# A change to a kernel

A Trainium2 kernel in raw Bass. Each change is traced through the code before it is run; then its result is given, and at the end why.

## The inputs

From the reference program:

~~~python
kernel_name = 'mk_gps_d1_gnn_r8_c06a70'
~~~

The reference program's inputs, by name, type and shape:

~~~text
x: float32 [6250, 512]
src: int32 [100000]
dst: int32 [100000]
L0_gnn_W_src: float32 [512, 512]
L0_gnn_b_src: float32 [512]
L0_gnn_W_dst: float32 [512, 512]
L0_gnn_b_dst: float32 [512]
L0_gnn_W_val: float32 [512, 512]
L0_gnn_b_val: float32 [512]
L0_gnn_attn_l: float32 [8, 64]
L0_gnn_attn_r: float32 [8, 64]
L0_mix_W_qkv: float32 [512, 1536]
L0_mix_random_matrix: float32 [64, 32]
L0_mix_W_out: float32 [512, 512]
L0_mix_b_out: float32 [512]
L0_ffn_Wr: float32 [512, 8]
L0_ffn_W1: float32 [8, 512, 256]
L0_ffn_W2: float32 [8, 256, 512]
~~~

## The kernel

This version passes the check below. Parts that the changes do not touch are left out, as marked.

~~~python
from contextlib import ExitStack
import numpy as np
import concourse.bass as bass
from concourse import mybir
F32 = mybir.dt.float32
F32R = mybir.dt.float32r
I32 = mybir.dt.int32
U16 = mybir.dt.uint16
U32 = mybir.dt.uint32
BF16 = mybir.dt.bfloat16
ALU = mybir.AluOpType
ACT = mybir.ActivationFunctionType
AX = mybir.AxisListType
ENGINE = mybir.EngineType
P = 128
N, D, E = 6250, 512, 100000
H, HF = 8, 64
HD = 32
X, XF = 8, 256
KC = D // P
NT = -(-N // P)
NP = NT * P
CH = 16
CJ = -(-E // (P * CH))
ET = CH * CJ
EP = ET * P
CL = CJ * P
ST = ET + NT - 1
# ... lines 29 to 32 left out
U = 16
G = 8
HALF = (D + H) // 2
V = 4
SG = ST // G
SETUP_DMAS, WEIGHT_DMAS, EXPERT_DMAS = 9, 7, 6
assert NT % 4 == 1 and ST % U == 0 and SG % 2 == 0 and U % (2 * V) == 0 and NT % 2 == 1
SEMAPHORES = (
    "dst_scan_in", "dst_stepped", "el_idx", "el_in0", "el_in1", "el_kept", "el_stored",
# ... lines 42 to 59 stand in the diff
    with eng.Fori(peeled, n // u) as i:
        for j in range(u):
            body(i * u + j, j, i)
    for t in range(n // u * u, n):
        body(t, t % u, t // u)
def wait_past(eng, sem, t, lag):
    if not isinstance(t, int) or t >= lag:
        eng.wait_ge(sem, t + (1 - lag))
def not_last(t):
    return not (isinstance(t, int) and t == NT - 1)
def later(t, lag):
    return not isinstance(t, int) or t >= lag
def gps_layer(nc, x, src_cols, dst_cols, dst_rows, w_src, b_src, w_dst, b_dst, w_val, b_val, attn_l,
              attn_r, w_qk_t, w_v, r_mat, w_out, b_out, w_r, w_1, w_2, out):
    el_table = nc.dram_tensor("el_table", (NP, H), F32, kind="Internal").ap()
    v_table = nc.dram_tensor("v_table", (NP, D), F32, kind="Internal").ap()
# ... lines 76 to 78 left out
    def rows(dram, t):
        return dram[bass.ds(t * P, P), :]
    with ExitStack() as ctx:
# ... lines 82 to 89 left out
        zeros = sb("zeros", [1, D], BF16)
# ... lines 91 to 100 left out
        real_row = sb("real_row", [P, NT])
        mean_rstd = sb("mean_rstd", [P, NT * 2])
        small = sb("small", [P, 2])
        bo_all = sb("bo_all", [P, D])
        ARENA = 41480
        with nc.sbuf_tensor("arena", [P, ARENA], F32) as arena:
            pass
        hi_at, ph_a = (-(-at_ // 8) * 8 for at_ in (2 * CL + 2, 3 * CL + 4 + ET * H))
        with ExitStack() as early:
# ... lines 110 to 118 stand in the diff
        wr_at = 2 * KC * X * XF
        sb("wr_room", [P, KC * X])
        wr_r = sb("wr_r", [P, KC, 2 * X], F32R)
        xt_hi = sb("xt_hi", [P, 2, D], F32R)
        xt_lo = sb("xt_lo", [P, 2, D], F32R)
        ht_hi = sb("ht_hi", [P, 2, D], F32R)
        ht_lo = sb("ht_lo", [P, 2, D], F32R)
# ... lines 126 to 130 left out
        def at(off, *shape, dt=None):
            n = int(np.prod(shape))
            assert off + n <= ARENA, (off, shape)
            v = arena[:, off:off + n]
            if dt is not None:
                v = v.bitcast(dt)
            if len(shape) == 2:
                v = v.rearrange("p (a b) -> p a b", a=shape[0])
            elif len(shape) == 3:
                v = v.rearrange("p (a b c) -> p a b c", a=shape[0], b=shape[1])
            return v
        t_el = at(0, CL)
        t_pen = at(CL, CL + 1)
        t_run = at(2 * CL + 2, CL)
        q_feat = at(0, 2, NP)
        e_el = at(3 * CL + 4, ET, H)
        o = ph_a
        wv = at(o, KC, D); o += KC * D
# ... lines 149 to 174 stand in the diff
        s_w2 = at(o, KC, D); o += KC * D
        s_al = at(o, D); o += D
        s_ar = at(o, D); o += D
        s_bs = at(o, D); o += D
        s_bd = at(o, D); o += D
        s_tmp = at(o, KC, D); o += KC * D
        s_wqt = at(o, 8, D); o += 8 * D
# ... lines 182 to 188 left out
        xn2 = [xn, mv]
        xm = at(ph_a, 4, D)
        norm = [ex[:, 0, :], mv[:, 0:2 * P]]
        qn = [feat[:, 0:2 * P].rearrange("p (c t) -> p c t", c=2), ex[:, 1, :].rearrange("p (c t) -> p c t", c=2)]
# ... lines 193 to 216 left out
        row = at(ph_a + (ET + NT) * H, 12, P)
        o = ph_a + (ET + NT) * H + 12 * P
# ... lines 219 to 235 left out
        gb = sb("gb", [P, 8])
        gate = sb("gate", [P, 2, 8])
        e_m = at(2 * CL + 2, ET, H)
        dst_scan = at(2 * CL + 2, CL, dt=I32)
        el_er_flat = el_er[:].rearrange("p t a -> p (t a)")
        er_flat = er_parts[:].rearrange("p t i h -> p (t i h)")
        e_er_flat = at(ph_a, (ET + NT) * H)
# ... lines 243 to 248 stand in the diff
            if name not in sems:
                sems[name] = sem(name)
            return sems[name]
        gathered = [sem(f"rows_gathered{j}") for j in range(U)]
        for name in SEMAPHORES:
            s(name)
        block = ctx.enter_context(nc.Block())
        def apart(eng, sem_, value):
            if not isinstance(value, int):
                value = eng.to_reg(value)
                eng.wait_ge(s("p_set"), 1)
# ... lines 260 to 266 left out
        def looked_up(engine, table, t, n, top):
            return nc.values_load_multi_w_load_instructions(
                table[0:1, bass.ds(t, n)], engines=(engine,), min_val=0, max_val=top,
                skip_runtime_bounds_check_because="the tables count edge tiles and node tiles, whatever dst holds")[1]
        @block.sync
        def _(sp):
            for dst, src in ((ends_of[:, 0, :], src_cols), (ends_of[:, 1, :], dst_cols), (s_w, by_chunk(w_src)),
                             (s_w2, by_chunk(w_dst)), (s_al, bcast(attn_l)), (s_ar, bcast(attn_r)),
                             (s_bs, bcast(b_src)), (s_bd, bcast(b_dst)),
                             (s_last[0:NT - 1, :].bitcast(I32), dst_cols[P - 1:P, :].broadcast_to([NT - 1, ET]))):
                sp.dma_start(dst, src).then_inc(s("setup_in"), 16)
            def scores(t, j, r):
                wait_past(sp, s("sc_xn"), t, 4)
                sp.dma_start(x4[:, j, :], rows(x, t)).then_inc(s(f"st_x{j}"), 16)
# ... lines 281 to 293 stand in the diff
            sp.dma_start(wo, by_chunk(w_out)).then_inc(s("wo_in"), 16)
            def mix_store(t, j):
                sp.wait_ge(s("mx_out"), t + 1)
                sp.dma_start(rows(x_mix, t), xm[:, j, :]).then_inc(s(f"mx_st{j}"), 16)
            def mix(t, j, r):
                if later(t, 4):
                    sp.wait_ge(s(f"mx_st{j}"), r * 16)
                sp.dma_start(xm[:, j, :], rows(x, t)).then_inc(s(f"mx_x{j}"), 16)
                if later(t, 3):
                    mix_store(t - 3, (j + 1) % 4)
            turns(sp, mix, NT, 4)
            for t in range(NT - 3, NT):
                mix_store(t, t % 4)
            for c in range(CH):
                sp.dma_start(dst_scan[c * H:(c + 1) * H, :], dst_rows[c:c + 1, :].broadcast_to([H, CL]))\
                  .then_inc(s("dst_scan_in"), 16)
            for j in range(4):
                sp.wait_ge(s(f"mx_st{j}"), 16 * ((NT - 1 - j) // 4 + 1))
            sp.wait_ge(s("p_ready"), 1)
            w1_by = w1.rearrange("p c (e f) -> p c e f", e=X)
            for c in range(KC):
                sp.dma_start(w1_by[:, c], w_1[:, c * P:(c + 1) * P, :].rearrange("e p f -> p e f")).then_inc(s("experts_in"), 16)
            sp.dma_start(w2, w_2.rearrange("e (c p) n -> p (e c) n", p=P)).then_inc(s("experts_in"), 16)
            sp.dma_start(wr, by_chunk(w_r)).then_inc(s("experts_in"), 16)
            sp.wait_ge(s("fin_st0"), 16 * (NT // 2 + 1))
            sp.wait_ge(s("fin_st1"), 16 * (NT // 2))
            sp.wait_ge(s("step_mm"), ST)
            def store(t, j, r):
                sp.wait_ge(s("ex_out"), t + 1)
                sp.dma_start(rows(out, t), dx[:, j, :]).then_inc(s(f"ex_st{j}"), 16)
            def moe(t, j, r):
                wait_past(sp, s("ex_tp"), t, 2)
                sp.dma_start(da[:, j % 2, :], rows(agg, t)).then_inc(s(f"jn_a{j % 2}"), 16)
                if later(t, 4):
                    sp.wait_ge(s(f"ex_st{j}"), r * 16)
                sp.dma_start(dx[:, j, :], rows(x_mix, t)).then_inc(s(f"jn_b{j}"), 16)
                if later(t, 3):
                    store(t - 3, (j + 1) % 4, r)
            turns(sp, moe, NT, 4)
            for t in range(NT - 3, NT):
                store(t, t % 4, t // 4)
            for j in range(4):
                sp.wait_ge(s(f"ex_st{j}"), 16 * ((NT - 1 - j) // 4 + 1))
        @block.gpsimd
        def _(pool):
            kw = dict(allow_small_or_imprecise_dtypes=True)
            pool.memset(ident[:], 0.0).then_inc(s("p_set"), 1)
            pool.memset(ones[:], 1.0).then_inc(s("p_set"), 1)
            pool.memset(zeros[:], 0.0).then_inc(s("p_set"), 1)
            pool.wait_ge(s("p_set"), 1)
            pool.affine_select(out=ident[:], in_=ident[:], compare_op=ALU.not_equal, fill=1.0, base=0,
                               pattern=[[-1, P]], channel_multiplier=1).then_inc(s("p_set"), 1)
            pool.iota(col_no[:], [[1, P]], base=0, channel_multiplier=0, **kw).then_inc(s("p_set"), 1)
            pool.iota(thr[:], [[0, 1]], base=P, channel_multiplier=P, **kw).then_inc(s("p_set"), 1)
            pool.iota(s_io, [[1, ST]], base=0, channel_multiplier=0, **kw).then_inc(s("p_set"), 1)
            pool.iota(real_row[:], [[P, NT]], base=0, channel_multiplier=1, **kw).then_inc(s("p_row"), 1)
            pool.wait_ge(s("p_row"), 1)
            pool.tensor_scalar(real_row[:], real_row[:], float(N), None, ALU.is_lt).then_inc(s("p_set"), 1)
# ... lines 352 to 358 stand in the diff
                apart(pool, s("st_agg"), t + 1)
                pool.tensor_scalar(ag2[:, slot, 1:2], ag2[:, slot, 1:2], LN_EPS, None, ALU.add).then_inc(s("st_eps"), 1)
                pool.wait_ge(s("st_eps"), t + 1)
                pool.tensor_tensor(ag2[:, slot, 1:2], ag2[:, slot, 1:2], power[:], ALU.pow).then_inc(s("st_inv"), 1)
            turns(pool, deviation)
            pool.wait_ge(s("setup_in"), SETUP_DMAS * 16)
            pool.wait_ge(s("el_stored"), 16)
            def keep(t, slot, r):
                pool.wait_ge(s(f"el_in{slot}"), (r + 1) * (16 * CH))
                pool.tensor_copy(e_el_flat[:, bass.ds(t * P, P)], got_el[:, slot].rearrange("p c h -> p (c h)"))\
                    .then_inc(s("el_kept"), 1)
            def gather(t, slot, r):
                wait_past(pool, s("el_kept"), t, 2)
                pool.tensor_copy(idx_el[:, slot, :], ends_of[:, 0, bass.ds(t * CH, CH)])\
                    .then_inc(s("el_idx"), 1)
                apart(pool, s("el_idx"), t + 1)
                for c in range(CH):
                    pool.indirect_dma_start(got_el[:, slot, c, :], None, el_table,
                                            bass.IndirectOffsetOnAxis(ap=idx_el[:, slot, c:c + 1], axis=0))\
                        .then_inc(s(f"el_in{slot}"), 16)
                if later(t, 1):
                    keep(t - 1, 1 - slot, (r - 1 if slot == 0 else r))
            turns(pool, gather, CJ)
            keep(CJ - 1, (CJ - 1) % 2, (CJ - 1) // 2)
            for name, n in (("pj_st0", NT // 2 + 1), ("pj_st1", NT // 2)):
                pool.wait_ge(s(name), 16 * n)
            pool.wait_ge(s("ends_stepped"), ST // U)
            pool.wait_ge(s("p_ready"), 1)
            def values(t, j, r):
                if j % 8 == 0:
                    wait_past(pool, s("step_pv"), t, 9)
                    pool.tensor_copy(idx[:, j:j + 8], ends_step[:, 0, bass.ds(t, 8)]).then_inc(s("step_idx"), 1)
                    apart(pool, s("step_idx"), r * (U // 8) + (j // 8 + 1))
                if later(t, U):
                    apart(pool, s("step_pv"), t + (1 - U))
                pool.indirect_dma_start(vg[:, j, :], None, v_table,
                                        bass.IndirectOffsetOnAxis(ap=idx[:, j:j + 1], axis=0))\
                    .then_inc(gathered[j], 16)
            turns(pool, values, ST, U)
            def inverse(t, slot, r):
                apart(pool, s("jn_ag"), t + 1)
                wait_past(pool, s("ex_xn"), t, 1)
                pool.tensor_scalar(inv[:], ag[:, 1:2], LN_EPS, None, ALU.add).then_inc(s("jn_eps"), 1)
                pool.wait_ge(s("jn_eps"), t + 1)
                pool.tensor_tensor(inv[:], inv[:], power[:], ALU.pow).then_inc(s("jn_inv"), 1)
            turns(pool, inverse)
        @block.scalar
        def _(act):
            act.wait_ge(s("r_zeroed"), 1)
            for dst, src in ((r_diag[0:HF, 0:HD], r_mat), (r_diag[HF:P, HD:2 * HD], r_mat),
                             (s_wqt, by_chunk(w_qk_t)), (wv, by_chunk(w_val)), (wmv, by_chunk(w_v)),
                             (bv_all, bcast(b_val)), (bo_all[:], bcast(b_out))):
                act.dma_start(dst, src).then_inc(s("weights_in"), 16)
            act.wait_ge(s("fold_mm"), KC)
            for c in range(KC):
                act.activation(wqk[:, c, :], bank[c][:], ACT.Copy).then_inc(s("fold_out"), 1)
            def scores(t, slot, r):
                act.wait_ge(s("sc_tp"), t + 1)
                wait_past(act, s("sc_mm"), t, 2)
                act.activation(xt[:, slot, :], bank[slot][:], ACT.Copy).then_inc(s("sc_xt"), 1)
# ... lines 419 to 425 stand in the diff
                wait_past(act, s("pj_q"), t, 2)
                act.activation(xp_hi[:, slot, :], bank[slot][:], ACT.Copy).then_inc(s("pj_xhi"), 1)
            def features(t):
                act.wait_ge(s("pj_kmin"), t + 1)
                act.activation(ex[:], ex[:], ACT.Exp).then_inc(s("pj_kexp"), 1)
            def keep_q(t):
                act.wait_ge(s("pj_kv"), t + 1)
                act.activation(q_feat[:, :, bass.ds(t * P, P)], bank[5][:, 0:2 * P].rearrange("p (c t) -> p c t", c=2),
                               ACT.Copy).then_inc(s("pj_qf"), 1)
            def proj(t, slot, r):
# ... lines 436 to 443 stand in the diff
            def edge_ends(t):
                for i, k in enumerate(looked_up(ENGINE.Activation, k_tab, t * U, U, ET - 1)):
                    last = act.activation(ends_step[:, :, bass.ds(t * U + i, 1)], ends_of[:, :, bass.ds(k, 1)], ACT.Copy)
                last.then_inc(s("ends_stepped"), 1)
            act.wait_ge(s("tab_d"), 4)
            act.wait_ge(s("setup_in"), SETUP_DMAS * 16)
            proj_hi(0, 0)
            turns(act, proj)
            for t in range(NT, ST // U):
# ... lines 453 to 458 stand in the diff
            def mix(t, slot, r):
                act.wait_ge(s("mx_norm"), t + 1)
                wait_past(act, s("mx_qn"), t, 2)
                act.activation(norm[slot], bank[slot][:, 0:2 * P], ACT.Copy, bias=1e-6).then_inc(s("mx_n1"), 1)
            turns(act, mix)
            def keep_hot(g, slot):
                act.wait_ge(s("er_tp"), g + 1)
                wait_past(act, s("er_mm"), g, 2)
                act.activation(hot_t[:, slot, :], turned_hot[slot][:, 0:G * P], ACT.Copy).then_inc(s("er_hot_t"), 1)
            def keep_er(g, slot, places):
                act.wait_ge(s("er_summed"), g + 1)
                for i, k in enumerate(places):
                    last = act.activation(e_er_flat[:, bass.ds(k * H, H)], er_run[:, slot, :, 1 + i], ACT.Copy)
                last.then_inc(s("er_kept"), 1)
            def places_of(g):
                return looked_up(ENGINE.Activation, keep_tab, g * G, G, ET + NT - 1)
            def expand(g, slot, r):
                if later(g, 1):
                    keep_hot(g - 1, 1 - slot)
                if later(g, 3):
# ... lines 479 to 481 left out
            turns(act, expand, SG, peeled=2)
# ... lines 483 to 485 left out
            for g in range(-(-CJ // 4)):
                n = min(4, CJ - 4 * g)
                act.wait_ge(s("tp_el"), g + 1)
                act.activation(t_el[:, g * D:g * D + n * P], bank[g % 4][:, 0:n * P], ACT.Copy).then_inc(s("tp_el_out"), 1)
            act.wait_ge(s("scan_v"), 1)
            act.activation(t_pen[:, 1:CL], t_pen[:, 1:CL], ACT.Copy, scale=-BIG).then_inc(s("pen_ready"), 1)
            m_flat = e_m.rearrange("p k h -> p (k h)")
            for g in range(-(-CJ // 4)):
                n = min(4, CJ - 4 * g)
                act.wait_ge(s("tp_m"), g + 1)
                act.activation(m_flat[:, 4 * g * P:(4 * g + n) * P], bank[g % 4][:, 0:n * P], ACT.Copy).then_inc(s("tp_m_out"), 1)
            act.wait_ge(s("sm_diff"), 1)
            act.activation(e_el, e_el, ACT.Exp).then_inc(s("p_ready"), 1)
            def finish(t, slot, r):
                act.wait_ge(s("tile_sum"), t + 1)
                if later(t, 2):
                    act.wait_ge(s(f"fin_st{slot}"), r * 16)
                for i in range(2):
                    last = act.activation(fin[:, slot, i * HALF:(i + 1) * HALF], bank[i][:, 0:HALF], ACT.Copy)
                last.then_inc(s("tile_out"), 1)
                act.wait_ge(s("tile_out"), t + 1)
                act.dma_start(rows(agg, t), fin[:, slot, :]).then_inc(s(f"fin_st{slot}"), 16)
            turns(act, finish)
            act.wait_ge(s("step_mm"), ST)
            act.wait_ge(s("fin_st0"), 16 * (NT // 2 + 1))
            act.wait_ge(s("fin_st1"), 16 * (NT // 2))
            act.wait_ge(s("experts_in"), EXPERT_DMAS * 16)
            act.activation(wr_r[:, :, 0:X], wr, ACT.Copy).then_inc(s("w_hi"), 1)
            for hi, w in ((w1_hi, w1), (w2_hi, w2)):
                for c in range(4):
                    n = w.shape[1] // 4
                    act.activation(by_part(hi[c], n), w[:, c * n:(c + 1) * n], ACT.Copy).then_inc(s("w_hi"), 1)
            def x_hi(t, slot):
                act.wait_ge(s("ex_tp"), t + 1)
                if later(t, 2):
                    act.wait_ge(s("ex_hmm"), 4 * t - 4)
                act.activation(xt_hi[:, slot, :], bank[slot][:], ACT.Copy).then_inc(s("ex_xhi"), 1)
# ... lines 523 to 529 left out
            def h_hi(n, q):
                act.wait_ge(s("ex_htp"), n + 1)
                wait_past(act, s("ex_ymm"), n, 2)
                act.activation(ht_hi[:, q % 2, :], bank[4][:], ACT.Copy).then_inc(s("ex_hhi"), 1)
# ... lines 534 to 537 left out
            def moe(t, j, r):
                more = not_last(t)
                for q in range(4):
                    h_hi(t * 4 + q, q)
                    if q == 1 and more:
                        x_hi(t + 1, (j + 1) % 2)
                    if q < 2 or more:
                        gelu(t * 4 + (q + 2), q)
                    if q == 2 and more:
                        exps(t + 1)
# ... lines 548 to 554 stand in the diff
            dve.tensor_copy(s_last[0:R_, :], s_last[0:R_, :].bitcast(I32)).then_inc(s("v_set"), 1)
            dve.wait_ge(s("v_set"), 1)
            dve.tensor_scalar(s_d[0:R_, 0:ET], s_last[0:R_, :], thr[0:R_, :], None, ALU.is_lt).then_inc(s("v_set"), 1)
            dve.wait_ge(s("v_set"), 2)
            dve.tensor_reduce(small[0:R_, 0:1], s_d[0:R_, 0:ET], AX.X, ALU.add).then_inc(s("v_set"), 1)
            dve.wait_ge(s("v_set"), 3)
            dve.scalar_tensor_tensor(small[0:R_, 1:2], thr[0:R_, :], 1.0 / P, small[0:R_, 0:1], ALU.mult, ALU.add)\
                .then_inc(s("v_set"), 1)
            dve.wait_ge(s("v_set"), 4)
            dve.tensor_scalar(s_cnt[0:R_, :], s_io[0:R_, :], small[0:R_, 1:2], None, ALU.is_ge).then_inc(s("tab_begun"), 1)
            n = 0
            for w, a, b, lo in ((s_w, s_al, s_bs, 0), (s_w2, s_ar, s_bd, H)):
                for c in range(KC):
                    dve.tensor_tensor(s_tmp[:, c, :], w[:, c, :], a, ALU.mult).then_inc(s("fold_v"), 1)
                n += KC
                dve.wait_ge(s("fold_v"), n)
                dve.tensor_reduce(wlr[:, :, lo:lo + H], s_tmp.rearrange("p c (h f) -> p c h f", f=HF), AX.X, ALU.add)\
                    .then_inc(s("fold_v"), 1)
                n += 1
                dve.wait_ge(s("fold_v"), n)
                dve.tensor_tensor(s_tmp[:, 0, :], b, a, ALU.mult).then_inc(s("fold_v"), 1)
                n += 1
                dve.wait_ge(s("fold_v"), n)
                dve.tensor_reduce(blr[:, lo:lo + H], s_tmp[:, 0, :].rearrange("p (h f) -> p h f", f=HF), AX.X, ALU.add)\
                    .then_inc(s("fold_v"), 1)
                n += 1
                dve.wait_ge(s("fold_v"), n)
            dve.wait_ge(s("tab_mm"), 1)
# ... lines 583 to 585 left out
            dve.tensor_copy(s_d[0:1, ST // 2:ST], bank[5][0:1, 0:ST // 2]).then_inc(s("tab_d"), 1)
            dve.wait_ge(s("tab_d"), 1)
            dve.tensor_copy(d_tab[:], s_d[0:1, 0:ST])
            dve.tensor_tensor(s_tmp[0:1, 0:2, :].rearrange("o a b -> o (a b)")[:, 0:ST], s_io[0:1, :], s_d[0:1, 0:ST],
                              ALU.subtract).then_inc(s("tab_k"), 1)
            k_row = s_tmp[0:1, 0:2, :].rearrange("o a b -> o (a b)")[:, 0:ST]
            c_row = s_tmp[0:1, 2:4, :].rearrange("o a b -> o (a b)")[:, 0:ST]
            dve.wait_ge(s("tab_k"), 1)
            dve.tensor_scalar(c_row, k_row, 1.0 / CJ, 0.5 / CJ - 0.5, ALU.mult, ALU.add).then_inc(s("tab_k"), 1)
            dve.wait_ge(s("tab_k"), 2)
            dve.tensor_scalar(c_row, c_row, ROUND, -ROUND, ALU.add, ALU.add).then_inc(s("tab_k"), 1)
            dve.tensor_scalar(k_row, k_row, float(CH), None, ALU.mult).then_inc(s("tab_k"), 1)
            dve.wait_ge(s("tab_k"), 4)
            dve.scalar_tensor_tensor(k_row, c_row, float(1 - CH * CJ), k_row, ALU.mult, ALU.add).then_inc(s("tab_k"), 1)
            dve.tensor_tensor(s_cnt[0:1, 0:ST - 1], s_d[0:1, 1:ST], s_d[0:1, 0:ST - 1], ALU.subtract)
            dve.memset(s_cnt[0:1, ST - 1:ST], 0.0).then_inc(s("tab_d"), 1)
            dve.wait_ge(s("tab_k"), 5)
            dve.wait_ge(s("tab_d"), 2)
            dve.tensor_copy(k_tab[:], k_row)
            dve.scalar_tensor_tensor(c_row, s_d[0:1, 0:ST], float(ET), k_row, ALU.add, ALU.subtract).then_inc(s("tab_k"), 1)
            dve.wait_ge(s("tab_k"), 6)
            dve.tensor_tensor(c_row, c_row, s_cnt[0:1, :], ALU.mult).then_inc(s("tab_k"), 1)
            dve.wait_ge(s("tab_k"), 7)
            dve.tensor_tensor(keep_tab[:], c_row, k_row, ALU.add)
            dve.memset(s_cnt[0:1, ST - 1:ST], 1.0).then_inc(s("tab_d"), 1)
            dve.wait_ge(s("tab_d"), 3)
            dve.scalar_tensor_tensor(turn_tab[:], s_d[0:1, 0:ST], 1.0, s_cnt[0:1, :], ALU.add, ALU.mult)\
                .then_inc(s("tab_d"), 1)
            def normed(out_, in_, t):
                return dve.tensor_scalar(out_, in_, mean_rstd[:, bass.ds(t * 2, 1)], mean_rstd[:, bass.ds(t * 2 + 1, 1)],
                                         ALU.subtract, ALU.mult)
            def score_in(t, j):
                slot = j % 2
                dve.wait_ge(s("st_inv"), t + 1)
                dve.tensor_copy(mean_rstd[:, bass.ds(t * 2, 2)], ag2[:, slot, :])
                wait_past(dve, s("sc_tp"), t, 2)
                dve.tensor_scalar(xn2[slot], x4[:, j, :], ag2[:, slot, 0:1], ag2[:, slot, 1:2], ALU.subtract, ALU.mult)\
                    .then_inc(s("sc_xn"), 1)
            def score_out(t, slot):
                dve.wait_ge(s("sc_mm"), t + 1)
                dve.tensor_tensor(el_er_flat[:, bass.ds(t * 2 * H, 2 * H)], bank[2 + slot][:, 0:2 * H], blr, ALU.add).then_inc(s("sc_out"), 1)
            def scores(t, j, r):
                dve.wait_ge(s(f"st_x{j}"), (r + 1) * 16)
                wait_past(dve, s("st_agg"), t, 1)
                wait_past(dve, s("sc_xn"), t, 2)
                dve.bn_stats(bn[:], x4[:, j, :]).then_inc(s("st_seen"), 1)
                apart(dve, s("st_seen"), t + 1)
                dve.bn_aggr(ag2[:, j % 2, :], bn[:]).then_inc(s("st_agg"), 1)
                if later(t, 1):
                    score_in(t - 1, (j - 1) % 4)
                if later(t, 3):
                    score_out(t - 3, (j - 1) % 2)
            turns(dve, scores, NT, 4)
            score_in(NT - 1, (NT - 1) % 4)
# ... lines 640 to 649 stand in the diff
                    .then_inc(s("pj_xt"), 1)
            def below(t):
                dve.wait_ge(s("pj_q"), t + 1)
                wait_past(dve, s("pj_kf"), t, 1)
                dve.tensor_scalar_min(ex_flat, bank[4][:], 0.0).then_inc(s("pj_kmin"), 1)
            def features(t):
# ... lines 656 to 676 stand in the diff
            def pw_lo(i, lo, w, hi):
# ... lines 678 to 688 stand in the diff
                dve.tensor_copy(er_parts[:, :, i, :], rest).then_inc(s("er_split"), 1)
                dve.wait_ge(s("er_split"), 2 * i + 1)
# ... lines 691 to 706 stand in the diff
                    last = dve.tensor_scalar(ks_diag[r_, c, r_], ones[r_, r_], ks_acc[r_, c:c + 1], None, ALU.mult)
            last.then_inc(s("g_in"), 1)
            def mix(t, j, r):
                slot = j % 2
                dve.wait_ge(s("mx_n1"), t + 1)
                dve.reciprocal(norm[slot], norm[slot]).then_inc(s("mx_n2"), 1)
                dve.wait_ge(s("mx_n2"), t + 1)
                wait_past(dve, s("mx_mm"), t, 2)
                dve.tensor_tensor(qn[slot], q_feat[:, :, bass.ds(t * P, P)],
                                  norm[slot].rearrange("p (c t) -> p c t", c=2), ALU.mult).then_inc(s("mx_qn"), 1)
                if later(t, 1):
                    mix_out(t - 1, (j - 1) % 4, (r if j else r - 1))
            def mix_out(t, j, r):
                dve.wait_ge(s(f"mx_x{j}"), (r + 1) * 16)
                dve.wait_ge(s("mx_mm"), t + 1)
                dve.tensor_tensor(xm[:, j, :], xm[:, j, :], bank[2 + j % 2][:], ALU.add).then_inc(s("mx_out"), 1)
            turns(dve, mix, NT, 4)
# ... lines 724 to 729 left out
            dve.tensor_tensor(same[:, :, :, 2:], by_group[:, :, :, 1:].broadcast_to([P, SG, H, G - 1]),
                              by_group[:, :, :, :G - 1].broadcast_to([P, SG, H, G - 1]), ALU.is_gt).then_inc(s("v_set"), 1)
            dve.wait_ge(s("v_set"), 5)
# ... lines 733 to 736 left out
            def er_sum(g, slot):
                dve.wait_ge(s("er_mm"), g + 1)
                dve.tensor_reduce(er_got[:, slot, :, 1:], bank[slot][:, 0:G * 3 * H].rearrange("p (g i h) -> p h g i", g=G, i=3),
                                  AX.X, ALU.add).then_inc(s("er_got"), 1)
                if later(g, 1):
# ... lines 742 to 761 left out
            dve.tensor_tensor(t_pen[:, 1:CL], dst_scan[:, 1:CL], dst_scan[:, 0:CL - 1], ALU.not_equal).then_inc(s("scan_v"), 1)
# ... lines 763 to 770 left out
            dve.tensor_tensor(e_el, e_el, e_er, ALU.add).then_inc(s("sm"), 1)
            dve.wait_ge(s("pen_ready"), 1)
            dve.wait_ge(s("tp_el_out"), -(-CJ // 4))
            dve.tensor_tensor_scan(t_run, t_pen[:, 0:CL], t_el, -BIG, ALU.add, ALU.max).then_inc(s("scan_v"), 1)
            dve.wait_ge(s("scan_v"), 3)
            dve.tensor_copy(edge_first[:, 2:3], t_run[:, CL - 1:CL]).then_inc(s("scan_ends"), 1)
# ... lines 777 to 802 left out
            dve.tensor_scalar_max(R(11).rearrange("o (c h) -> o h c", h=H), hc(R(IN_)), -BIG).then_inc(s("row_in"), 1)
            dve.wait_ge(s("row_back"), 1)
            dve.tensor_copy(col[:, 0:1], bank[6][:, 0:1]).then_inc(s("scan_v"), 1)
            dve.wait_ge(s("scan_v"), 4)
            dve.tensor_tensor_scan(t_run, t_pen[:, 0:CL], t_el, col[:, 0:1], ALU.add, ALU.max).then_inc(s("scan_v"), 1)
# ... lines 808 to 811 left out
            dve.tensor_copy(edge_first[:, 3:4], t_el[:, 0:1]).then_inc(s("scan_ends"), 1)
# ... lines 813 to 817 left out
            dve.tensor_scalar_max(R(11).rearrange("o (c h) -> o h c", h=H), hc(R(IN_)), -BIG).then_inc(s("row_in"), 1)
            dve.wait_ge(s("row_back"), 2)
            dve.tensor_copy(col[:, 1:2], bank[6][:, 0:1]).then_inc(s("scan_v"), 1)
# ... lines 821 to 824 left out
            dve.scalar_tensor_tensor(e_el, e_el, NEG_SLOPE, e_el, ALU.mult, ALU.max).then_inc(s("sm"), 1)
            dve.wait_ge(s("tp_m_out"), -(-CJ // 4))
            dve.tensor_tensor(e_m, e_m, e_er, ALU.add).then_inc(s("sm"), 1)
            dve.wait_ge(s("sm"), 3)
            dve.scalar_tensor_tensor(e_m, e_m, NEG_SLOPE, e_m, ALU.mult, ALU.max).then_inc(s("sm"), 1)
            dve.wait_ge(s("sm"), 4)
            dve.tensor_tensor(e_el, e_el, e_m, ALU.subtract).then_inc(s("sm_diff"), 1)
# ... lines 832 to 849 left out
            def w_lo(lo, w, hi, c, n):
# ... lines 851 to 859 left out
                dve.tensor_scalar_max(den[:], da[:, slot, D:D + H], 1e-16).then_inc(s("jn_n"), 1)
                dve.wait_ge(s(f"jn_b{j}"), (r + 1) * 16)
                dve.tensor_tensor(dx[:, j, :], dx[:, j, :], bo_all[:], ALU.add).then_inc(s("jn_n"), 1)
# ... lines 863 to 866 left out
                dve.tensor_tensor(by_head, by_head, den[:].unsqueeze(2).broadcast_to([P, H, HF]), ALU.mult).then_inc(s("jn_n"), 1)
                dve.wait_ge(s("jn_n"), t * 4 + 4)
                dve.tensor_tensor(dx[:, j, :], da[:, slot, 0:D], dx[:, j, :], ALU.add).then_inc(s("jn_x"), 1)
# ... lines 870 to 917 left out
            dve.tensor_tensor(wr_r[:, :, X:2 * X], wr, wr_r[:, :, 0:X].bitcast(F32), ALU.subtract).then_inc(s("w_lo"), 1)
# ... lines 919 to 950 left out
        def _(pe):
            def product(dst, pairs, opened=True, closed=True):
                n = len(pairs)
                for i, (a, b) in enumerate(pairs):
                    last = pe.matmul(dst, a, b, start=(opened and i == 0), stop=(closed and i == n - 1))
                return last
            def transposed(dst, src, n=KC):
                for c in range(n):
                    last = pe.transpose(dst[:, c * P:(c + 1) * P], src[:, c * P:(c + 1) * P], ident[:])
                return last
            def split_product(dst, parts, opened=True, closed=True):
                return product(dst, [pair for a, a_lo, b, b_lo in parts for pair in ((a, b), (a, b_lo), (a_lo, b))],
                               opened, closed)
            pe.wait_ge(s("ident_ready"), 1)
            pe.wait_ge(s("tab_begun"), 1)
            for i in range(2):
                last = product(bank[4 + i][:, 0:ST // 2], [(ones[0:NT - 1, :], s_cnt[0:NT - 1, i * (ST // 2):(i + 1) * (ST // 2)])])
            last.then_inc(s("tab_mm"), 1)
            pe.wait_ge(s("weights_in"), WEIGHT_DMAS * 16)
            for c in range(KC):
                for j in range(8):
                    last = product(bank[c][:, j * HF:(j + 1) * HF], [(s_wqt[:, j, c * P:(c + 1) * P], r_diag)])
                last.then_inc(s("fold_mm"), 1)
            pe.wait_ge(s("fold_out"), KC)
            pe.wait_ge(s("fold_v"), 14)
            def score(t, slot):
                pe.wait_ge(s("sc_xt"), t + 1)
                wait_past(pe, s("sc_out"), t, 2)
                product(bank[2 + slot][:, 0:2 * H], [(xt[:, slot, c * P:(c + 1) * P], wlr[:, c, :]) for c in range(KC)])\
                    .then_inc(s("sc_mm"), 1)
            def scores(t, slot, r):
                pe.wait_ge(s("sc_xn"), t + 1)
                wait_past(pe, s("sc_xt"), t, 2)
                transposed(bank[slot], xn2[slot]).then_inc(s("sc_tp"), 1)
                if later(t, 1):
                    score(t - 1, 1 - slot)
            turns(pe, scores, peeled=2)
            score(NT - 1, 0)
            pe.wait_ge(s("sc_out"), NT)
            def x_chunk(slot, c):
                return xp_hi[:, slot, c * P:(c + 1) * P], xp_lo[:, slot, c * P:(c + 1) * P]
            def projected(dst, slot, hi, lo, t, n):
# ... lines 993 to 1028 stand in the diff
                last = product(bank[c][:], [(kvt_diag[:, j, :], wo[:, j, :]) for j in (2 * c, 2 * c + 1)])
            last.then_inc(s("g_mm"), 1)
            pe.wait_ge(s("g_out"), 2)
            def mixed(t, slot):
                pe.wait_ge(s("mx_qn"), t + 1)
                wait_past(pe, s("mx_out"), t, 2)
                product(bank[2 + slot][:], [(qn[slot][:, c, :], g_mat[:, c, :]) for c in range(2)]).then_inc(s("mx_mm"), 1)
            def mix(t, slot, r):
                wait_past(pe, s("mx_n1"), t, 2)
                for c in range(2):
                    last = product(bank[slot][:, c * P:(c + 1) * P], [(ks_diag[:, c, :], q_feat[:, c, bass.ds(t * P, P)])])
                last.then_inc(s("mx_norm"), 1)
                if later(t, 1):
                    mixed(t - 1, 1 - slot)
            turns(pe, mix, peeled=2)
            mixed(NT - 1, 0)
            def er_of(g, slot):
                pe.wait_ge(s("er_hot_t"), g + 1)
                wait_past(pe, s("er_got"), g, 2)
                for i, d in enumerate(looked_up(ENGINE.PE, d_tab, g * G, G, NT - 1)):
                    last = product(bank[slot][:, i * 3 * H:(i + 1) * 3 * H],
                                   [(hot_t[:, slot, i * P:(i + 1) * P], er_flat[:, bass.ds(d * 3 * H, 3 * H)])])
                last.then_inc(s("er_mm"), 1)
            def expand(g, slot, r):
                pe.wait_ge(s("er_hot"), g + 1)
                wait_past(pe, s("er_hot_t"), g, 2)
                for i in range(G):
                    last = pe.transpose(turned_hot[slot][:, i * P:(i + 1) * P], hot_b[:, slot, i, :], ident_b[:])
                last.then_inc(s("er_tp"), 1)
                if later(g, 1):
                    er_of(g - 1, 1 - slot)
            pe.wait_ge(s("mx_out"), NT)
            turns(pe, expand, SG, peeled=2)
# ... lines 1062 to 1064 left out
            for g in range(-(-CJ // 4)):
                if g >= 4:
                    pe.wait_ge(s("tp_el_out"), g - 3)
                for i in range(min(4, CJ - 4 * g)):
                    last = pe.transpose(bank[g % 4][:, i * P:(i + 1) * P], e_el_flat[:, (4 * g + i) * P:(4 * g + i + 1) * P], ident[:])
                last.then_inc(s("tp_el"), 1)
            pe.wait_ge(s("scan_ends"), 1)
            for i in range(3):
                last = pe.transpose(bank[5][0:1, i * P:(i + 1) * P], edge_first[:, i:i + 1], ident[:])
# ... lines 1074 to 1083 left out
            for g in range(-(-CJ // 4)):
                if g >= 4:
                    pe.wait_ge(s("tp_m_out"), g - 3)
                for i in range(min(4, CJ - 4 * g)):
                    last = pe.transpose(bank[g % 4][:, i * P:(i + 1) * P], t_el[:, (4 * g + i) * P:(4 * g + i + 1) * P], ident[:])
                last.then_inc(s("tp_m"), 1)
            pe.wait_ge(s("tp_m_out"), -(-CJ // 4))
            def empty(opened, closed):
                for i in range(2):
                    last = pe.matmul(bank[i][:, 0:HALF], zeros[0:1, 0:P], zeros[0:1, 0:HALF], start=opened, stop=closed)
                return last
            ends = []
            def step(t, j, r):
# ... lines 1097 to 1100 left out
                for i in range(2):
                    last = pe.matmul(bank[i][:, 0:HALF], hot[:, j // V % 2, j % V, :], pv[:, j % V, i * HALF:(i + 1) * HALF],
# ... lines 1103 to 1105 left out
                    empty(False, True).then_inc(s("tile_sum"), 1)
                    pe.wait_ge(s("tile_out"), turn)
# ... lines 1108 to 1131 left out
            def summed(n, q, t):
# ... lines 1133 to 1137 left out
                split_product(bank[5][:], [(ht_hi[:, q % 2, c * P:(c + 1) * P], ht_lo[:, q % 2, c * P:(c + 1) * P],
                                            w2_hi[q][:, c, :], w2_lo[q][:, c, :]) for c in range(KC)],
                              opened=(q == 0), closed=(q == 3)).then_inc(s("ex_ymm"), 1)
# ... lines 1141 to 1203 left out
~~~

## The check

Each version is built for the chip and then run in the instruction-level simulator with its race detector on. The run must end, and the outputs must be finite and agree with the reference within bounds. A version can fail by a data race, a semaphore race, a deadlock, NaN or inf, wrong values, a read of memory that it has not written, or a refusal by the build. The simulator fills memory that was never written with NaN and refuses most reads of bytes that still belong to an earlier tile.

## Change 1, to the kernel above

~~~diff
--- before.py
+++ after.py
@@ -42,18 +42,18 @@
     "ends_stepped", "ends_tp", "er_carried", "er_got", "er_hot", "er_hot_t", "er_kept", "er_mm",
     "er_split", "er_summed", "er_tp", "ex_exp", "ex_g", "ex_gelu", "ex_hhi", "ex_hmm", "ex_hs",
     "ex_ht", "ex_htp", "ex_lg", "ex_nmax", "ex_out", "ex_st0", "ex_st1", "ex_st2", "ex_st3",
-    "ex_tp", "ex_xhi", "ex_xn", "ex_xt", "ex_ymm", "experts_in", "fin_st0", "fin_st1",
-    "fold_mm", "fold_out", "fold_v", "g_in", "g_mm", "g_out", "ident_ready", "jn_a0", "jn_a1",
-    "jn_ag", "jn_b0", "jn_b1", "jn_b2", "jn_b3", "jn_bn", "jn_eps", "jn_inv", "jn_n", "jn_x",
-    "mx_mm", "mx_n1", "mx_n2", "mx_norm", "mx_out", "mx_qn", "mx_st0", "mx_st1", "mx_st2",
-    "mx_st3", "mx_x0", "mx_x1", "mx_x2", "mx_x3", "p_ready", "p_row", "p_set", "pen_ready",
-    "pj_kexp", "pj_kf", "pj_kmin", "pj_kv", "pj_kva", "pj_mv", "pj_mvs", "pj_q", "pj_qf",
-    "pj_st0", "pj_st1", "pj_tp", "pj_v", "pj_vout", "pj_x0", "pj_x1", "pj_xhi", "pj_xn",
-    "pj_xt", "pw_hi", "pw_lo", "r_zeroed", "row_back", "row_in", "row_v", "sc_mm", "sc_out",
-    "sc_tp", "sc_xn", "sc_xt", "scan_done", "scan_ends", "scan_v", "setup_in", "sm", "sm_diff",
-    "st_agg", "st_eps", "st_inv", "st_seen", "st_x0", "st_x1", "st_x2", "st_x3", "step_idx",
-    "step_mm", "step_pv", "tab_begun", "tab_d", "tab_k", "tab_mm", "tile_out", "tile_sum",
-    "tp_el", "tp_el_out", "tp_m", "tp_m_out", "v_set", "w_hi", "w_lo", "weights_in", "wo_in")
+    "ex_tp", "ex_xhi", "ex_xn", "ex_xt", "ex_ymm", "experts_in", "fin_st0", "fin_st1", "fold_mm",
+    "fold_out", "fold_v", "g_in", "g_mm", "g_out", "ident_ready", "jn_a0", "jn_a1", "jn_ag",
+    "jn_b0", "jn_b1", "jn_b2", "jn_b3", "jn_bn", "jn_eps", "jn_inv", "jn_n", "jn_x", "mx_mm",
+    "mx_n1", "mx_n2", "mx_norm", "mx_out", "mx_qn", "mx_st0", "mx_st1", "mx_st2", "mx_st3",
+    "mx_x0", "mx_x1", "mx_x2", "mx_x3", "p_ready", "p_row", "p_set", "pen_ready", "pj_kexp",
+    "pj_kf", "pj_kmin", "pj_kv", "pj_tt", "pj_q", "pj_qf", "pj_st0", "pj_st1", "pj_tp", "pj_v",
+    "pj_vout", "pj_x0", "pj_x1", "pj_xhi", "pj_xn", "pj_xt", "pw_hi", "pw_lo", "r_zeroed",
+    "row_back", "row_in", "row_v", "sc_mm", "sc_out", "sc_tp", "sc_xn", "sc_xt", "scan_done",
+    "scan_ends", "scan_v", "setup_in", "sm", "sm_diff", "st_agg", "st_eps", "st_inv", "st_seen",
+    "st_x0", "st_x1", "st_x2", "st_x3", "step_idx", "step_mm", "step_pv", "tab_begun", "tab_d",
+    "tab_k", "tab_mm", "tile_out", "tile_sum", "tp_el", "tp_el_out", "tp_m", "tp_m_out", "v_set",
+    "w_hi", "w_lo", "weights_in", "wo_in", "pj_x2", "pj_x3")
 def turns(eng, body, n=NT, u=2, peeled=1):
     for t in range(u * peeled):
         body(t, t % u, t // u)
@@ -110,9 +110,11 @@
             def sb_early(name, shape, dt=F32R):
                 return early.enter_context(nc.sbuf_tensor(name, shape, dt))
             sb_early("low_room", [P, hi_at])
-            wv_hi, wmv_hi, wqk_hi = (sb_early(f"{n}_hi", [P, KC, D]) for n in ("wv", "wmv", "wqk"))
-            sb_early("edges_room", [P, ph_a - hi_at - 3 * KC * D])
-            wv_lo, wmv_lo, wqk_lo = (sb_early(f"{n}_lo", [P, KC, D]) for n in ("wv", "wmv", "wqk"))
+            wv_hi, wqk_hi = (sb_early(f"{n}_hi", [P, KC, D]) for n in ("wv", "wqk"))
+            sb_early("edges_room", [P, ph_a - hi_at - 2 * KC * D])
+            wv_lo = sb_early("wv_lo", [P, KC, D])
+            sb_early("wmv_room", [P, KC, D])
+            wqk_lo = sb_early("wqk_lo", [P, KC, D])
             xp_hi, xp_lo = (sb_early(f"xp_{n}", [P, 2, D]) for n in ("hi", "lo"))
         w1_hi = [sb(f"w1_hi{c}", [P, X * XF], F32R) for c in range(KC)]
         w2_hi = [sb(f"w2_hi{c}", [P, KC, D], F32R) for c in range(4)]
@@ -149,26 +151,24 @@
         wmv = at(o, KC, D); o += KC * D
         wqk = at(o, KC, D); o += KC * D
         o += 4 * D
-        wo = at(ph_a + KC * D, KC, D)
+        wo = at(ph_a + 2 * KC * D, KC, D)
         e_er = at(ph_a, ET, H)
         bv_all = at(o, D); o += D
         wlr = at(o, KC, 2 * H); o += KC * 2 * H
         blr = at(o, 2 * H); o += 2 * H
-        at_acc = at(o, KC * HF + 2)
-        kvt_acc = at(o, KC, HF); o += KC * HF
         ks_acc = at(o, 2); o += 2
         r_diag = at(o, HF); o += HF
         g_mat = at(o, 2, D); o += 2 * D
         kvt_diag = at(o, KC, P); o += KC * P
         ks_diag = at(o, 2, P); o += 2 * P
         xs_at = o
-        xs = at(o, 2, D); o += 2 * D
+        xs = at(o, 4, D); o += 2 * D
         xn = at(o, D); o += D
         xt = at(o, 2, D); o += 2 * D
         vs = at(o, 2, D); o += 2 * D
         mv = at(o, D); o += D
         ex = at(o, 2, 2 * P); o += 4 * P
-        feat = xt[:, 0, :]
+        feat = xt[:, 1, :]
         assert o <= ARENA, o
         o = 0
         s_w = at(o, KC, D); o += KC * D
@@ -243,6 +243,8 @@
         e_el_flat = e_el.rearrange("p k h -> p (k h)")
         bank = [ctx.enter_context(nc.psum_tensor(f"bank{i}", [P, D], F32)) for i in range(7)]
         bank_b = ctx.enter_context(nc.psum_tensor("bank_b", [P, 2 * D], BF16))
+        ks_sum = bank_b[:].bitcast(F32)[:, 0:2]
+        key_sum = [bank[3], bank[6]]
         turned_hot = [bank_b, bank[6][:].bitcast(BF16)]
         sems = {}
         def s(name):
@@ -281,13 +283,13 @@
             turns(sp, scores, NT, 4)
             sp.wait_ge(s("sc_out"), NT)
             sp.dma_start(el_table.rearrange("(t p) h -> p t h", p=P), el_er[:, :, 0:H]).then_inc(s("el_stored"), 16)
-            def proj(t, slot, r):
-                wait_past(sp, s("pj_xn"), t, 2)
-                sp.dma_start(xs[:, slot, :], rows(x, t)).then_inc(s(f"pj_x{slot}"), 16)
+            def proj(t, j, r):
+                wait_past(sp, s("pj_kv"), t, 4)
+                sp.dma_start(xs[:, j, :], rows(x, t)).then_inc(s(f"pj_x{j}"), 16)
                 if later(t, 1):
                     sp.wait_ge(s("pj_vout"), t)
-                    sp.dma_start(rows(v_table, t - 1), vs[:, 1 - slot, :]).then_inc(s(f"pj_st{1 - slot}"), 16)
-            turns(sp, proj)
+                    sp.dma_start(rows(v_table, t - 1), vs[:, (j - 1) % 2, :]).then_inc(s(f"pj_st{(j - 1) % 2}"), 16)
+            turns(sp, proj, NT, 4)
             sp.wait_ge(s("pj_vout"), NT)
             sp.dma_start(rows(v_table, NT - 1), vs[:, (NT - 1) % 2, :]).then_inc(s("pj_st0"), 16)
             sp.wait_ge(s("pj_q"), NT)
@@ -352,7 +354,6 @@
             pool.memset(r_diag, 0.0).then_inc(s("r_zeroed"), 1)
             pool.memset(kvt_diag, 0.0).then_inc(s("p_set"), 1)
             pool.memset(ks_diag, 0.0).then_inc(s("p_set"), 1)
-            pool.memset(at_acc, 0.0).then_inc(s("p_set"), 1)
             pool.memset(power[:], -0.5).then_inc(s("p_row"), 1)
             pool.wait_ge(s("p_row"), 2)
             def deviation(t, slot, r):
@@ -419,7 +420,7 @@
             turns(act, scores)
             act.wait_ge(s("sc_mm"), NT)
             act.wait_ge(s("sc_xn"), NT)
-            for hi, w in ((wv_hi, wv), (wmv_hi, wmv), (wqk_hi, wqk)):
+            for hi, w in ((wv_hi, wv), (wqk_hi, wqk)):
                 act.activation(hi[:], w, ACT.Copy).then_inc(s("pw_hi"), 1)
             def proj_hi(t, slot):
                 act.wait_ge(s("pj_tp"), t + 1)
@@ -436,8 +437,6 @@
                 if later(t, 1):
                     features(t - 1)
                     keep_q(t - 1)
-                act.wait_ge(s("pj_mv"), t + 1)
-                act.activation(mv, bank[3][:], ACT.Copy).then_inc(s("pj_mvs"), 1)
                 if not_last(t):
                     proj_hi(t + 1, 1 - slot)
                 edge_ends(t)
@@ -453,6 +452,10 @@
                 edge_ends(t)
             features(NT - 1)
             keep_q(NT - 1)
+            act.wait_ge(s("pj_kv"), NT)
+            act.activation(xs[:, 0, :], key_sum[0][:], ACT.Copy).then_inc(s("pj_tt"), 1)
+            act.wait_ge(s("pj_tt"), 3)
+            act.activation(xs[:, 2, :], bank[0][:], ACT.Copy).then_inc(s("pj_tt"), 1)
             act.wait_ge(s("g_mm"), 1)
             for c in range(2):
                 act.activation(g_mat[:, c, :], bank[c][:], ACT.Copy).then_inc(s("g_out"), 1)
@@ -548,7 +551,7 @@
             turns(act, moe, NT, 4)
         @block.vector
         def _(dve):
-            dve.wait_ge(s("p_set"), 11)
+            dve.wait_ge(s("p_set"), 10)
             dve.tensor_copy(ident_b[:], ident[:]).then_inc(s("ident_ready"), 1)
             dve.wait_ge(s("setup_in"), SETUP_DMAS * 16)
             R_ = NT - 1
@@ -640,10 +643,6 @@
             for t in range(NT - 3, NT):
                 score_out(t, t % 2)
             dve.wait_ge(s("weights_in"), WEIGHT_DMAS * 16)
-            def kv_add(t):
-                dve.wait_ge(s("pj_kv"), t + 1)
-                wait_past(dve, s("pj_kva"), t, 1)
-                dve.tensor_tensor(at_acc, at_acc, bank[6][:, 0:KC * HF + 2], ALU.add).then_inc(s("pj_kva"), 1)
             def proj_lo(t, slot):
                 dve.wait_ge(s("pj_xhi"), t + 1)
                 dve.tensor_tensor(xp_lo[:, slot, :], bank[slot][:], xp_hi[:, slot, :].bitcast(F32), ALU.subtract)\
@@ -656,21 +655,21 @@
                 dve.wait_ge(s("pj_kexp"), t + 1)
                 wait_past(dve, s("pj_kv"), t, 1)
                 dve.scalar_tensor_tensor(feat, bank[4][:], 0.0, ex_flat, ALU.max, ALU.add).then_inc(s("pj_kf"), 1)
-            def proj(t, slot, r):
+            def normalized(t, j, r):
+                dve.wait_ge(s(f"pj_x{j}"), (r + 1) * 16)
+                normed(xs[:, j, :], xs[:, j, :], t).then_inc(s("pj_xn"), 1)
+            def proj(t, j, r):
+                slot = j % 2
                 if later(t, 1):
                     below(t - 1)
                 if not_last(t):
-                    dve.wait_ge(s(f"pj_x{1 - slot}"), (r + (1 if slot == 0 else 2)) * 16)
-                    dve.wait_ge(s("pj_tp"), t + 1)
-                    normed(xn, xs[:, 1 - slot, :], t + 1).then_inc(s("pj_xn"), 1)
+                    normalized(t + 1, (j + 1) % 4, (r if j < 3 else r + 1))
                 if later(t, 1):
                     features(t - 1)
                 dve.wait_ge(s("pj_v"), t + 1)
                 if later(t, 2):
-                    dve.wait_ge(s(f"pj_st{slot}"), r * 16)
+                    dve.wait_ge(s(f"pj_st{slot}"), ((r * 2 + 1) if j >= 2 else r * 2) * 16)
                 dve.tensor_tensor(vs[:, slot, :], bank[2][:], bv_all, ALU.add).then_inc(s("pj_vout"), 1)
-                if later(t, 1):
-                    kv_add(t - 1)
                 if not_last(t):
                     proj_lo(t + 1, 1 - slot)
             ex_flat = ex.rearrange("p a b -> p (a b)")
@@ -678,11 +677,9 @@
                 dve.wait_ge(s("pw_hi"), i + 1)
                 dve.tensor_tensor(lo[:], w, hi[:].bitcast(F32), ALU.subtract).then_inc(s("pw_lo"), 1)
             pw_lo(0, wv_lo, wv, wv_hi)
-            dve.wait_ge(s("pj_x0"), 16)
-            normed(xn, xs[:, 0, :], 0).then_inc(s("pj_xn"), 1)
-            pw_lo(1, wmv_lo, wmv, wmv_hi)
+            normalized(0, 0, 0)
+            pw_lo(1, wqk_lo, wqk, wqk_hi)
             proj_lo(0, 0)
-            pw_lo(2, wqk_lo, wqk, wqk_hi)
             dve.wait_ge(s("sc_out"), NT)
             for i in range(3):
                 rest = el_er[:, :, H:2 * H] if i == 0 else er_rest[:]
@@ -691,16 +688,21 @@
                 if i < 2:
                     dve.tensor_tensor(er_rest[:], rest, er_parts[:, :, i, :], ALU.subtract).then_inc(s("er_split"), 1)
                     dve.wait_ge(s("er_split"), 2 * i + 2)
-            turns(dve, proj)
+            turns(dve, proj, NT, 4)
             below(NT - 1)
             features(NT - 1)
-            kv_add(NT - 1)
-            dve.wait_ge(s("pj_kva"), NT)
+            dve.wait_ge(s("pj_kv"), NT)
+            dve.tensor_copy(ks_acc, ks_sum)
+            dve.tensor_copy(xs[:, 1, :], key_sum[1][:]).then_inc(s("pj_tt"), 1)
+            dve.wait_ge(s("pj_tt"), 3)
+            dve.tensor_copy(xs[:, 3, :], bank[1][:]).then_inc(s("pj_tt"), 1)
+            dve.wait_ge(s("pj_tt"), 6)
+            kvt = bank[2][:, 0:KC * HF].rearrange("p (j n) -> p j n", j=KC)
             for j in range(KC):
                 for i in range(2):
                     b = (2 * j + i) % 4
                     dve.tensor_copy(kvt_diag[i * HF:(i + 1) * HF, j, b * HD:(b + 1) * HD],
-                                    kvt_acc[i * HF:(i + 1) * HF, j, i * HD:(i + 1) * HD])
+                                    kvt[i * HF:(i + 1) * HF, j, i * HD:(i + 1) * HD])
             for c in range(2):
                 for b in range(4):
                     r_ = slice(b * HD, (b + 1) * HD)
@@ -993,36 +995,48 @@
                 if not later(t, 1):
                     pe.wait_ge(s("pw_lo"), n)
                 return split_product(dst, [(*x_chunk(slot, c), hi[:, c, :], lo[:, c, :]) for c in range(KC)])
-            def kv(t):
-                pe.wait_ge(s("pj_mvs"), t + 1)
+            def kv(t, j):
                 pe.wait_ge(s("pj_kf"), t + 1)
-                wait_past(pe, s("pj_kva"), t, 1)
                 wait_past(pe, s("pj_qf"), t, 1)
                 transposed(bank[5], feat, 2)
                 kf = feat[:, 2 * P:4 * P]
-                for j in range(KC):
-                    product(bank[6][:, j * HF:(j + 1) * HF], [(mv[:, j * P:(j + 1) * P], kf[:, j * HF:(j + 1) * HF])])
+                opened, closed = not later(t, 1), not not_last(t)
                 for c in range(2):
-                    last = product(bank[6][:, KC * HF + c:KC * HF + c + 1],
-                                   [(kf[:, c * P:(c + 1) * P], real_row[:, bass.ds(t, 1)])])
+                    product(key_sum[c][:], [(kf[:, c * P:(c + 1) * P], xs[:, j, :])], opened, closed)
+                if opened:
+                    pe.matmul(ks_sum, zeros[0:1, 0:P], zeros[0:1, 0:2], start=True, stop=False)
+                for c in range(2):
+                    last = product(ks_sum[:, c:c + 1], [(kf[:, c * P:(c + 1) * P], real_row[:, bass.ds(t, 1)])], False, False)
+                if closed:
+                    last = pe.matmul(ks_sum, zeros[0:1, 0:P], zeros[0:1, 0:2], start=False, stop=True)
                 last.then_inc(s("pj_kv"), 1)
-            def turn_over(t, slot):
+            def turn_over(t, j):
                 pe.wait_ge(s("pj_xn"), t + 1)
                 wait_past(pe, s("pj_xt"), t, 2)
-                transposed(bank[slot], xn).then_inc(s("pj_tp"), 1)
-            def proj(t, slot, r):
+                transposed(bank[j % 2], xs[:, j, :]).then_inc(s("pj_tp"), 1)
+            def proj(t, j, r):
+                slot = j % 2
                 pe.wait_ge(s("pj_xt"), t + 1)
                 wait_past(pe, s("pj_vout"), t, 1)
                 projected(bank[2][:], slot, wv_hi, wv_lo, t, 1).then_inc(s("pj_v"), 1)
                 if later(t, 1):
-                    kv(t - 1)
-                projected(bank[3][:], slot, wmv_hi, wmv_lo, t, 2).then_inc(s("pj_mv"), 1)
+                    kv(t - 1, (j - 1) % 4)
                 if not_last(t):
-                    turn_over(t + 1, 1 - slot)
-                projected(bank[4][:], slot, wqk_hi, wqk_lo, t, 3).then_inc(s("pj_q"), 1)
+                    turn_over(t + 1, (j + 1) % 4)
+                projected(bank[4][:], slot, wqk_hi, wqk_lo, t, 2).then_inc(s("pj_q"), 1)
             turn_over(0, 0)
-            turns(pe, proj)
-            kv(NT - 1)
+            turns(pe, proj, NT, 4)
+            kv(NT - 1, (NT - 1) % 4)
+            pe.wait_ge(s("pj_tt"), 2)
+            for c in range(2):
+                last = transposed(bank[c], xs[:, c, :])
+            last.then_inc(s("pj_tt"), 1)
+            pe.wait_ge(s("pj_tt"), 5)
+            for j in range(KC):
+                last = product(bank[2][:, j * HF:(j + 1) * HF],
+                               [(wmv[:, c, j * P:(j + 1) * P], xs[:, 2 + j // 2, c * P + j % 2 * HF:c * P + j % 2 * HF + HF])
+                                for c in range(KC)])
+            last.then_inc(s("pj_tt"), 1)
             pe.wait_ge(s("g_in"), 1)
             pe.wait_ge(s("wo_in"), 16)
             for c in range(2):
~~~

### Trace

1. Hunks in order.
- Semaphore list: drops `pj_kva`, `pj_mv`, `pj_mvs`; adds `pj_tt`, `pj_x2`, `pj_x3`.
- Early buffers: `wmv_hi` and `wmv_lo` go, and `wmv_room` keeps the gap.
- Arena: `wo` moves to ph_a+2*KC*D, `at_acc` and `kvt_acc` go, `xs` has four slots with `o` advanced by two, `feat` becomes `xt[:, 1, :]`.
- PSUM: `ks_sum` in bank_b, `key_sum` in banks 3 and 6.
- SP: `proj` in four slots.
- Pool: one memset less; DVE waits for 10.
- ACT: no `wmv_hi`, no mv copy; two tail copies.
- DVE: in-place `normalized`, no `kv_add`, new tail.
- PE: `kv` accumulates over all tiles; a transpose and a product with `wmv` at the end.

2. Addresses. NT=49, NP=6272, CL=6272, ET=784, so hi_at=12552 and ph_a=25096. `wv_hi` is 12552..14600 and `wqk_hi` 14600..16648, above q_feat (0..12544) and below e_el (18820). `wv_lo` is 25096..27144, `wmv_room` 27144..29192, `wqk_lo` 29192..31240. These match `wv`, `wmv` and `wqk`, so both lo parts are written in place and `wmv` stays fp32. xp takes 31240..33288, the 4*D gap. `xs_at` becomes 35738 and `o` ends at 40346, under 41480.

3. Does the four-slot `xs` run over live data? Slots 2 and 3 are `xn` and `xt[:, 0, :]`. The first `proj` load follows `sp.wait_ge(s("sc_out"), NT)`. DVE raises `sc_out` after `sc_mm`, so PE has finished with `xt` and, earlier on its queue, `xn`. During proj `xn` is unused and `feat` sits in slot 1 of `xt`, one past `xs`. The definitions of `x4` and `er_rest` are left out. An alias of `er_rest` with this range cannot be excluded or assumed.

4. `p_set`: ident, ones, zeros, affine_select, col_no, thr, s_io and real_row's tensor_scalar make 8; kvt_diag and ks_diag make 10. `dve.wait_ge(s("p_set"), 10)` agrees. PE follows `ident_ready`, so `zeros` and `real_row` are written before use.

5. Slot reuse on SP. At t=4, `wait_past(sp, s("pj_kv"), t, 4)` waits for 1: kv(0) is done with slot 0, and the transpose of tile 0 came earlier on PE. At t=24 it waits for 21, which covers tile 20. At t=48, 45 covers tile 44. Each `pj_x{j}` therefore has one DMA in flight.

6. `normalized(t + 1, (j + 1) % 4, (r if j < 3 else r + 1))`: t=0 gives slot 1, wait 16; t=3 gives slot 0, r=1, wait 32, tile 4's load; t=47 (j=3, r=11) gives slot 0, r=12, wait 208, which is 13 loads. Tile 0 uses `normalized(0, 0, 0)`. The dropped `pj_tp` wait guarded the single `xn`; each tile is now normalized in its own slot, reused only under step 5.

7. Stores. SP stores tile t-1 from `vs[:, (j - 1) % 2]`, the right parity since four is even. DVE waits for t//2 stores: t=2 gives 1, t=3 gives 1, t=4 gives 2, t=27 (j=3, r=6) gives 13, t=48 gives 24. The formula yields each. The final totals remain 25 and 24, as Pool waits.

8. Can proj deadlock? PE at t runs v(t), kv(t-1), turn_over(t+1), qk(t). kv(t-1) needs `pj_kf` t, from DVE features(t-1), which needs ACT exp(t-1), which needs below(t-1) and qk(t-1). turn_over(t+1) needs normalized(t+1), placed before features on DVE. Its load needs `pj_vout` t and kv(t-3). ACT's proj_hi(t+1) needs turn_over(t+1), after kv(t-1), and ACT does exp before keep_q. No cycle appears at t=0, t=1 or a middle trip.

9. Bank hazards. Bank 4 is rewritten by qk(t) after kv(t-1) waited on `pj_kf` t, so DVE has finished reading tile t-1. Bank 2 waits on `pj_vout`. Bank 5 waits on `pj_qf`. Banks 0/1 wait on `pj_xt`, and DVE's `pj_xt` follows `pj_xhi`. `feat` is overwritten only after `pj_kv` covers the previous tile. Banks 3 and 6 have no reader until the tail; bank 3's score reader ended before PE's `sc_out` NT.

10. Accumulation flags. kv(0) runs in peeled trip 1 with an integer t: opened. In the loop both flags are false. kv(48,0) is integer: closed. Each `key_sum[c]` holds one group alone in its bank. For `ks_sum` a two-column zero matmul with start clears the bank's bits and sets both columns; the one-column products then add. The Trainium skill's PSUM page says a matmul without the first flag adds where the bit is set, column by column, so the second column is not lost. The closing zero matmul adds nothing. No printed line uses bank_b before `expand`, behind `mx_out`.

11. Is the algebra equal? key_sum[c] is [128 features, 512 x columns]. The transpose gives, in bank c, x chunk cc against the features of c. The product takes `wmv[:, c, j*P:...]` against `xs[:, 2 + j // 2, c*P + j%2*HF ...]`, that is features (j//2)*128 + (j%2)*64 = 64j, the old `kf[:, j*HF...]`. Summing over four x chunks gives (x·wmv)ᵀ·kf. Padding rows are handled as before if x is zero-padded there: normalized zero is zero, and `real_row` masks the key sum.

12. `pj_tt`. ACT's and DVE's first copies make 2 (neither adds more before 3). PE waits 2 and makes 3 on its last transpose; both engines wait 3 and make 5; PE waits 5 and makes 6; DVE waits 6. No wait can be met by a partial set. ACT's copy into `xs[:, 0, :]` follows `pj_kv` NT, so kv(48) has read slot 0. DVE's uncounted `ks_acc` copy precedes its counted `xs[:, 1, :]` copy on the same in-order queue, and several DVE instructions and the wait for 6 stand before its use as a scalar.

13. Does `wmv` survive to that product? `wo` now lands at 29192..31240, dead `wqk_lo`, after `pj_q` NT. `xm` covers 25096..27144, dead `wv_lo`. Neither touches 27144..29192. Bank 2 is free because DVE made `pj_vout` 49 before its tail copies. DVE's `kvt` reads of bank 2 end before `g_in`, and `mixed` writes it after `g_out`.

14. Weights: ACT raises `pw_hi` for wv, then wqk; DVE uses indices 0 and 1; PE waits `pw_lo` 1 and 2. Operands: SBUF sources for PE, fp32 SBUF outputs for the PSUM copies, each matmul output within one bank. All are legal.

15. Weighing: no fault follows from the printed lines. The riskiest new access is the load into `xs` slots 2 and 3 over the score buffers, and later over normalized tiles; `sp.wait_ge(s("sc_out"), NT)` and `wait_past(sp, s("pj_kv"), t, 4)` close it. What remains is an alias in omitted lines, or a builder objection to the `ks_sum` view. The forecast is a pass.

Verdict before the run: it passes the check (chance of passing: 85 in 100).

### Result

The version passed the check. It also gave the right result on a Trainium2 chip.

## Why change 1 passed

A near version read memory that it had not written, or went out of bounds:

~~~text
RuntimeError: Attempt to read data for sbuf tensor arena (id: 25) accessed memory that's potentially conflicting with
  - xp_hi (line 111, 
~~~

From that version to this one:

~~~diff
--- before.py
+++ after.py
@@ -113,5 +113,7 @@
             wv_hi, wqk_hi = (sb_early(f"{n}_hi", [P, KC, D]) for n in ("wv", "wqk"))
             sb_early("edges_room", [P, ph_a - hi_at - 2 * KC * D])
-            wv_lo, wqk_lo = (sb_early(f"{n}_lo", [P, KC, D]) for n in ("wv", "wqk"))
+            wv_lo = sb_early("wv_lo", [P, KC, D])
+            sb_early("wmv_room", [P, KC, D])
+            wqk_lo = sb_early("wqk_lo", [P, KC, D])
             xp_hi, xp_lo = (sb_early(f"xp_{n}", [P, 2, D]) for n in ("hi", "lo"))
         w1_hi = [sb(f"w1_hi{c}", [P, X * XF], F32R) for c in range(KC)]
@@ -1002,6 +1004,10 @@
                 for c in range(2):
                     product(key_sum[c][:], [(kf[:, c * P:(c + 1) * P], xs[:, j, :])], opened, closed)
+                if opened:
+                    pe.matmul(ks_sum, zeros[0:1, 0:P], zeros[0:1, 0:2], start=True, stop=False)
                 for c in range(2):
-                    last = product(ks_sum[:, c:c + 1], [(kf[:, c * P:(c + 1) * P], real_row[:, bass.ds(t, 1)])], opened, closed)
+                    last = product(ks_sum[:, c:c + 1], [(kf[:, c * P:(c + 1) * P], real_row[:, bass.ds(t, 1)])], False, False)
+                if closed:
+                    last = pe.matmul(ks_sum, zeros[0:1, 0:P], zeros[0:1, 0:2], start=False, stop=True)
                 last.then_inc(s("pj_kv"), 1)
             def turn_over(t, j):
~~~

The easiest break was placement. Each early `lo` buffer must lie on the weight it is computed from. `sb_early("wmv_room", [P, KC, D])` fills 27144..29192, so `wqk_lo` falls on `wqk` (29192..31240), `xp_hi` starts at 31240, and `wmv` stays intact for the late product.

Without the room, `wqk_lo` takes 27144..29192, over `wmv`, and `xp_hi` takes 29192..30216, over the first half of `wqk`. ACT may write `xp_hi` once `pj_tp` is 1, and no wait holds it behind `pw_lo(1, wqk_lo, wqk, wqk_hi)`, which reads `wqk`. The message names a read of `arena` conflicting with `xp_hi`. That `wqk` read is the likely one, as the message names no instruction. The deciding rule, that most reads must not hit bytes now held by another tensor, comes from the message and the check.

The near version had a second weakness, not run to a value. Both `ks_sum` columns opened with `start` in one bank. By the PSUM skill page the second start clears the first column's bit, so tile 1 would overwrite tile 0's sum there. Now one zero matmul opens both columns and all later products add.

The trace in hindsight. The forecast was right. Steps 2 and 13 closed the placement risk: `wqk_lo` 29192..31240 sits on `wqk`, and nothing touches `wmv` at 27144..29192. Step 10 closed the two-column accumulation. Recounted, the arena offsets, the slot waits (1, 21, 45), the 208 and the store counts 13 and 24 all hold. Step 15 named the `xs` slots as riskiest, while the near run failed on the placement. Step 3 left the omitted definitions of `x4` and `er_rest` open and step 15 a builder objection to the `ks_sum` view; the pass settles these for the build and simulator, and the result on the chip was right.

To carry over. When a buffer is removed from a group laid over other buffers by allocation order, recompute the address of each later one and check that it still lies on its partner. When two accumulation groups are open at once in the same PSUM bank and quadrant, let only the first matmul there carry the start flag.
